# A change to a kernel

A Trainium2 kernel in raw Bass for eight cores. Each change is traced through the code before it is run; then its result is given, and at the end why.

## The inputs

From the reference program:

~~~python
kernel_name = 'mk_seq_preln_d1_jaxref_1024_888129'
def setup_inputs(seed: int = 0):
    np.random.seed(seed)
    _w = jnp.asarray
    def _L0_attn_setup():
        import jax, jax.numpy as jnp
        import numpy as np
        B, N, DIM = (2, 4096, 1024)
        H, DH, F = (16, 64, 256)
        key = jax.random.key(seed)
        ks = jax.random.split(key, 12)
        s = 1.0 / np.sqrt(DIM)
        inp = {'x': jax.random.normal(ks[0], (B, N, DIM), jnp.float32), 'Wq': jax.random.normal(ks[1], (DIM, H * DH), jnp.float32) * s, 'bq': jax.random.normal(ks[2], (H * DH,), jnp.float32) * 0.02, 'Wk': jax.random.normal(ks[3], (DIM, H * DH), jnp.float32) * s, 'bk': jax.random.normal(ks[4], (H * DH,), jnp.float32) * 0.02, 'Wv': jax.random.normal(ks[5], (DIM, H * DH), jnp.float32) * s, 'bv': jax.random.normal(ks[6], (H * DH,), jnp.float32) * 0.02, 'Wproj': jax.random.normal(ks[7], (H * DH, DIM), jnp.float32) * s, 'bproj': jax.random.normal(ks[8], (DIM,), jnp.float32) * 0.02, 'wq_feat': jax.random.normal(ks[9], (DH, F), jnp.float32) / np.sqrt(DH), 'wk_feat': jax.random.normal(ks[10], (DH, F), jnp.float32) / np.sqrt(DH)}
        return inp
    _L0_attn_in = _L0_attn_setup()
    def _L0_ffn_setup():
        import jax, jax.numpy as jnp
        import numpy as np
        D_MODEL = 1024
        D_FF = 4096
        NUM_EXPERTS = 8
        B, N = (16, 1024)
        key = jax.random.key(seed)
        ks = jax.random.split(key, 7)
        s_in = 1.0 / np.sqrt(D_MODEL)
        s_ff = 1.0 / np.sqrt(D_FF)
        return {'x': jax.random.normal(ks[0], (B, N, D_MODEL), dtype=jnp.float32), 'Wr': jax.random.uniform(ks[1], (D_MODEL, NUM_EXPERTS), jnp.float32, -s_in, s_in), 'br': jax.random.uniform(ks[2], (NUM_EXPERTS,), jnp.float32, -s_in, s_in), 'W1': jax.random.uniform(ks[3], (NUM_EXPERTS, D_MODEL, D_FF), jnp.float32, -s_in, s_in), 'b1': jax.random.uniform(ks[4], (NUM_EXPERTS, D_FF), jnp.float32, -s_in, s_in), 'W2': jax.random.uniform(ks[5], (NUM_EXPERTS, D_FF, D_MODEL), jnp.float32, -s_ff, s_ff), 'b2': jax.random.uniform(ks[6], (NUM_EXPERTS, D_MODEL), jnp.float32, -s_ff, s_ff)}
    _L0_ffn_in = _L0_ffn_setup()
    _d = {
        "L0_attn_x": _L0_attn_in["x"],
        "L0_attn_Wq": _L0_attn_in["Wq"],
        "L0_attn_bq": _L0_attn_in["bq"],
        "L0_attn_Wk": _L0_attn_in["Wk"],
        "L0_attn_bk": _L0_attn_in["bk"],
        "L0_attn_Wv": _L0_attn_in["Wv"],
        "L0_attn_bv": _L0_attn_in["bv"],
        "L0_attn_Wproj": _L0_attn_in["Wproj"],
        "L0_attn_bproj": _L0_attn_in["bproj"],
        "L0_attn_wq_feat": _L0_attn_in["wq_feat"],
        "L0_attn_wk_feat": _L0_attn_in["wk_feat"],
        "L0_ffn_Wr": _L0_ffn_in["Wr"],
        "L0_ffn_br": _L0_ffn_in["br"],
        "L0_ffn_W1": _L0_ffn_in["W1"],
        "L0_ffn_b1": _L0_ffn_in["b1"],
        "L0_ffn_W2": _L0_ffn_in["W2"],
        "L0_ffn_b2": _L0_ffn_in["b2"],
    }
    _x0 = _d["L0_attn_x"]
    _d["L0_attn_x"] = jax.random.normal(jax.random.fold_in(jax.random.key(seed), 1), (8, 8192, 1024), dtype=_x0.dtype)
    del _x0
    return _d
~~~

## The kernel

This version passes the check below. Parts that the changes do not touch are left out, as marked.

~~~python
import contextlib
import numpy as np
# ... lines 3 to 9 stand in the diff
I32 = mybir.dt.int32
AF = mybir.ActivationFunctionType
ALU = mybir.AluOpType
AXX = mybir.AxisListType.X
N_CORES = 8
SEQ = 8192
D = 1024
H = 16
FD = 256
DFF = 4096
NEXP = 8
TG = 512
NG = SEQ // TG
NSUB = SEQ // 128
NU = 8 * NG
TC = 256
NCT = SEQ // TC
# ... lines 27 to 29 left out
RING = 11
NSLOT = NU + LAG_P + 4
KB = 1024
SMALL0 = 16512
# ... lines 34 to 41 stand in the diff
F1_POS = {tf: i for i, tf in enumerate(F1_ORDER)}
F1_DONE = [max(F1_POS[(t, fc)] for fc in range(32)) + 1 for t in range(NCT)]
def build_program():
    nc = bass.Bass("TRN2", target_bir_lowering=False)
    x_d = nc.dram_tensor("x", [SEQ, D], F32, kind="ExternalInput")
    wq_d = nc.dram_tensor("wq", [D, D], F32, kind="ExternalInput")
# ... lines 48 to 63 stand in the diff
    eyef_d = nc.dram_tensor("eyef", [128, 128], F32, kind="ExternalInput")
    out_d = nc.dram_tensor("out", [SEQ, D], F32, kind="ExternalOutput")
    x1_scr = nc.dram_tensor("x1scr", [SEQ, D], F32, kind="Internal")
    xn_scr = nc.dram_tensor("xnscr", [NG, 128, 8, TG], BF16, kind="Internal")
    y_scr = nc.dram_tensor("yscr", [SEQ, D], BF16, kind="Internal")
    ds_scr = nc.dram_tensor("dsscr", [NG, H, TG], F32, kind="Internal")
    di_scr = nc.dram_tensor("discr", [NG, H, TG], F32, kind="Internal")
# ... lines 71 to 74 left out
    def small(name, shape, dt):
        n = 4 * int(np.prod(shape[1:]))
        t = at(name, shape, dt, small_at[0])
        small_at[0] += (n + 31) // 32 * 32
        assert small_at[0] <= MAIN0
        return t
    def main(name, shape, dt, kb):
        return at(name, shape, dt, MAIN0 + int(kb * KB))
    def sem(name):
        return ctx.enter_context(nc.semaphore(name))
    epscol = small("epscol", [128, 1], F32)
    eyef = small("eyef_s", [128, 128], F32)
# ... lines 87 to 109 stand in the diff
    rstdy = small("rstdy", [128, 4], F32)
    wk = main("wk_s", [128, 8, D], BF16, 0)
    wv = main("wv_s", [128, 8, D], BF16, 16)
    wq = main("wq_s", [128, 8, D], BF16, 32)
    wp = main("wp_s", [128, 8, D], BF16, 48)
    xnT = [main(f"xnT{i}", [128, 8, TG], BF16, 64 + 8 * i) for i in range(2)]
    kT = main("kT", [128, 8, TG], BF16, 80)
    v = [main(f"v{i}", [128, 4, H, 65], BF16, 88 + 8.125 * i) for i in range(2)]
    kp = [main(f"kp{i}", [128, 2, 1024], BF16, 104.25 + 4 * i) for i in range(2)]
    ctxacc = main("ctxacc", [65, H * FD], F32, 112.25)
    xa = [main(f"xa{i}", [128, D], F32, 128.25 + 4 * i) for i in range(8)]
    xn = [main(f"xn{i}", [128, 4, D], BF16, 160.25 + 8 * i) for i in range(2)]
    bvrep = main("bvrep_s", [128, D], F32, 176.25)
    dinvb = main("dinvb", [128, 8, TG], F32, 0)
    attT = [main(f"attT{i}", [128, 8, TG], BF16, 16 + 8 * i) for i in range(2)]
    qT = main("qT", [128, 8, TG], BF16, 80)
    xb = [main(f"xb{i}", [128, D], F32, 88 + 4 * i) for i in range(8)]
    wr = main("wr_s", [128, 512], F32, 120)
    qp = [main(f"qp{i}", [128, 2048], BF16, 128.25 + 4 * i) for i in range(RING)]
    y = [main(f"y{i}", [128, D], BF16, 172.25 + 2 * i) for i in range(8)]
    b0 = 188.25
    eye = main("eye", [128, 128], BF16, b0)
    wqf = main("wqf_s", [128, FD], BF16, b0 + 0.25)
    wkf = main("wkf_s", [128, FD], BF16, b0 + 0.75)
    ctxT = main("ctxT", [128, 32, 64], BF16, b0 + 1.25)
    ks = main("ks", [128, 32, 32], BF16, b0 + 5.25)
    bprep = main("bprep_s", [128, D], F32, b0 + 7.25)
# ... lines 137 to 160 stand in the diff
    s_wk = [sem(f"s_wk{i}") for i in range(2)]
    s_wv = [sem(f"s_wv{i}") for i in range(2)]
    s_wq = sem("s_wq")
    s_wp = sem("s_wp")
    s_ms = sem("s_memset")
    s_d = sem("s_dve_chain")
    s_xa = [sem(f"s_xa{i}") for i in range(8)]
    s_va = sem("s_va")
    s_ln = sem("s_ln")
    s_rstd = sem("s_rstd")
# ... lines 171 to 176 stand in the diff
    s_vmm = sem("s_vmm")
    s_vev = sem("s_vev")
    s_kf = sem("s_kf")
    s_kexp = sem("s_kexp")
# ... lines 181 to 187 left out
    s_qf = sem("s_qf")
# ... lines 189 to 209 left out
    s_rdve = sem("s_router_dve")
    s_rpe = sem("s_router_pe")
    s_idx = sem("s_idx")
    s_gb1 = sem("s_gb1")
    s_gb2 = sem("s_gb2")
    s_gw1 = [sem(f"s_gw1_{i}") for i in range(5)]
    s_gw2 = [sem(f"s_gw2_{i}") for i in range(4)]
    s_ytc = [sem(f"s_ytc{i}") for i in range(3)]
    s_x1c = [sem(f"s_x1c{i}") for i in range(3)]
    s_f1 = sem("s_f1")
    s_hev = sem("s_hev")
# ... lines 221 to 227 stand in the diff
                sp.wait_ge(s_aff, n - 7)
            sp.dma_start(out=xa[n % 8][:, :], in_=x_d[n * 128:(n + 1) * 128, :]
                         ).then_inc(s_xa[n % 8], 16)
        def load_xn(g):
            sp.wait_ge(s_xst[g % 2], 16 * (NG // 2))
            if g < 2:
                sp.wait_ge(s_vmm, 8 * (NG - 1 + g))
            else:
                sp.wait_ge(s_qmm, 8 * (g - 1))
            sp.dma_start(out=xnT[g % 2][:, :, :], in_=xn_scr[g]).then_inc(s_xnl[g % 2], 16)
# ... lines 238 to 258 stand in the diff
        for u in range(NSLOT + 1):
            if u % 4 == 1 and 0 <= (u - 5) // 4 < 2 * NG:
                hf = (u - 5) // 4
                g, r0 = hf // 2, 2 * (hf % 2)
# ... lines 263 to 269 left out
            if u % 4 == 3 and 0 <= (u - 7) // 4 < 2 * NG:
# ... lines 271 to 276 left out
                if hf == 0:
                    sp.wait_ge(s_kmm, NU)
                if hf >= 2:
                    sp.wait_ge(s_att, 4 * (hf - 1))
                for par in range(2):
                    sp.dma_start(out=dinvb[64 * par:64 * par + 64, h0 // 2:h0 // 2 + 4, :],
                                 in_=di_scr[g, h0 + par:h0 + 8:2, :].partition_broadcast(64)
                                 ).then_inc(s_dbc[hf % 2], 16)
            if u % 8 == 1 and 2 <= (u + 15) // 8 < NG:
# ... lines 286 to 304 left out
                sp.dma_start(out=y_scr[n * 128:(n + 1) * 128, :], in_=y[n % 8][:, :]
                             ).then_inc(s_yst[n % 8], 16)
            if u == 3:
                sp.wait_ge(s_cfin, 8)
# ... lines 309 to 314 stand in the diff
                    load_x1(sp, n)
        for t in range(NCT):
            if t + 3 < NCT:
                sp.wait_ge(s_f1, F1_DONE[t])
                load_yt(sp, t + 3)
            for n in (2 * t, 2 * t + 1):
                sp.wait_ge(s_oc, 2 * n + 2)
                sp.dma_start(out=out_d[n * 128:(n + 1) * 128, :], in_=x1c[n % 3][:, :]
# ... lines 323 to 328 left out
    def load_yt(sp, t):
        for n in (2 * t, 2 * t + 1):
            sp.wait_ge(s_yst[n % 8], 16 * (n // 8 + 1))
        sp.dma_start_transpose(out=ytc[t % 3][:, :, :], in_=y_scr[t * TC:(t + 1) * TC, :]
                               ).then_inc(s_ytc[t % 3], 16)
    def load_x1(sp, n):
        sp.wait_ge(s_x1st[n % 8], 16 * (n // 8 + 1))
        sp.dma_start(out=x1c[n % 3][:, :], in_=x1_scr[n * 128:(n + 1) * 128, :]
                     ).then_inc(s_x1c[n % 3], 16)
    def act_prog(act):
        n_ln = [0]
        def rstd_of(s_var, n_var, var, ln, out, s_out):
            act.wait_ge(s_var, n_var)
            act.activation(ln, var, AF.Ln, bias=epscol[:, :], scale=1.0).then_inc(s_ln, 1)
# ... lines 343 to 354 stand in the diff
                           ).then_inc(s_kev, 1)
        def k_exp(g, p):
            n = 8 * g + p
            for par in range(2):
# ... lines 359 to 361 left out
                act.activation(kp[p % 2][:, par, :], PF[par][:, :], AF.Exp).then_inc(s_kexp, 1)
        def q_ev(n):
            act.wait_ge(s_qmm, n + 1)
            act.activation(qT[:, n % 8, :], PK[:, :], AF.Identity,
                           bias=bqc[:, n % 8:n % 8 + 1], scale=1.0).then_inc(s_qev, 1)
        def q_exp(u, fc):
            act.wait_ge(s_qf, 2 * u + fc + 1)
            if fc == 0 and u >= RING:
                act.wait_ge(s_n, u - RING + 1)
# ... lines 371 to 384 stand in the diff
                elif p >= 1:
                    if p == 1:
                        act.wait_ge(s_const, 16 * N_CONST)
                    q_ev(p - 1)
                if p == 4 and g + 3 < NG:
                    rstd_a(g + 3)
        for u in range(NSLOT + 1):
            if u < NU:
                q_exp(u, 0)
            if u + LAG_Q < NU:
                q_ev(u + LAG_Q)
            if u < NU:
                q_exp(u, 1)
# ... lines 398 to 404 stand in the diff
                           scale=1.0).then_inc(s_hev, 1)
    def dve_prog(dve):
        n_d = [0]
        def mark(ins):
            n_d[0] += 1
            ins.then_inc(s_d, 1)
            return n_d[0]
        def stats_a(g, s):
            n = 4 * g + s
            dve.wait_ge(s_xa[n % 8], 16 * (n // 8 + 1))
            b = 12 * s
# ... lines 416 to 440 stand in the diff
            if g == 0:
                dve.tensor_copy(dst, PC[0:65, :]).then_inc(s_cev, 1)
            else:
# ... lines 444 to 450 stand in the diff
                              bvrep[:, half * 512:half * 512 + 512]
                              .rearrange("p (a b) -> p a b", b=64), ALU.add).then_inc(s_vev, 1)
        def c_fin(p):
            pv = PT[:, 0:260].rearrange("p (a b) -> p a b", b=65)
# ... lines 455 to 457 left out
        def att(n):
# ... lines 459 to 464 left out
            dve.tensor_tensor(attT[g % 2][:, p, :], PV[:, :], dinvb[:, p, :], ALU.mult
                              ).then_inc(s_att, 1)
        def d_add(hf):
# ... lines 468 to 470 left out
            dve.tensor_scalar(dsb[:, :], PD, 1e-6, None, ALU.add).then_inc(s_dadd, 1)
# ... lines 472 to 476 left out
        def x1_ev(w):
            n, half = w // 2, w % 2
            dve.wait_ge(s_pr, w + 1)
            if half == 0:
                dve.wait_ge(s_xbp, n + 1)
            dst = xb[n % 8][:, half * 512:half * 512 + 512]
            dve.tensor_tensor(dst, PR[w % 2], dst, ALU.add).then_inc(s_x1, 1)
        def stats_y(w):
            n, half = w // 2, w % 2
# ... lines 486 to 488 left out
            c = mark(dve.bn_stats(bsty[:, b + 6 * half:b + 6 * half + 6],
                                  xb[n % 8][:, half * 512:half * 512 + 512]))
            if half == 1:
                dve.wait_ge(s_d, c)
                dve.bn_aggr(mvy[:, 2 * s:2 * s + 2],
                            bsty[:, b:b + 12].rearrange("p (a b) -> p a b", b=6)
                            ).then_inc(s_vy, 1)
        def apply_y(n):
# ... lines 497 to 501 left out
            dve.tensor_scalar(y[n % 8][:, :], xb[n % 8][:, :], mvy[:, 2 * s:2 * s + 1],
                              rstdy[:, s:s + 1], ALU.subtract, ALU.mult).then_inc(s_yaff, 1)
        dve.memset(epscol[:, :], 1e-5).then_inc(s_ms, 1)
        for i in range(2):
            dve.memset(v[i][:, :, :, 64:65], 1.0).then_inc(s_ms, 1)
# ... lines 507 to 546 stand in the diff
                    c_fin(p - 2)
        for u in range(NSLOT + 1):
            if u == 0:
                c_acc(NG - 1, 7)
# ... lines 551 to 553 left out
            if 0 <= u - LAG_P - 1 < NU:
# ... lines 555 to 558 left out
            if u % 4 == 3 and 0 <= (u - 7) // 4 < 2 * NG:
                d_rec((u - 7) // 4)
            if 0 <= u - LAG_N < NU:
                att(u - LAG_N)
            if u % 4 == 0 and 0 <= (u - 4) // 4 < 2 * NG:
                d_add((u - 4) // 4)
            if 0 <= u - LAG_P < NU:
# ... lines 566 to 568 left out
        c = mark(dve.scalar_tensor_tensor(dsb[:, :], PT[:, :], 1.0, wr[:, :], ALU.mult,
                                          ALU.mult, accum_out=part[:, :]))
        dve.wait_ge(s_d, c)
        dve.tensor_scalar(rsum[:, :], rc[:, 16:24], part[:, :], None, ALU.mult
                          ).then_inc(s_rdve, 1)
        dve.wait_ge(s_rpe, 1)
        c = mark(dve.scalar_tensor_tensor(score[:, :], PK[:, 0:8], 1.0 / SEQ, rc[:, 0:8],
                                          ALU.mult, ALU.add))
        dve.wait_ge(s_d, c)
        c = mark(dve.reduce_max(smax[:, :], score[:, :], axis=AXX))
        dve.wait_ge(s_d, c)
        c = mark(dve.tensor_scalar(cand[:, :], score[:, :], smax[:, :], -8.0, ALU.is_ge,
                                   ALU.mult))
# ... lines 582 to 593 stand in the diff
            dve.wait_ge(s_x1c[n % 3], 16 * (n // 3 + 1))
            c = mark(dve.tensor_tensor(xt[:, :], xt[:, :], b2rep[:, :], ALU.add))
            dve.wait_ge(s_d, c)
            for half in range(2):
                dve.wait_ge(s_f2, 2 * n + half + 1)
                dst = xt[:, half * 512:half * 512 + 512]
                dve.tensor_tensor(dst, P2[2 * (n % 2) + half], dst, ALU.add).then_inc(s_oc, 1)
    def pe_prog(pe):
        def t_a(g, p):
# ... lines 603 to 618 stand in the diff
                pe.wait_ge(s_wk[p // 4], 16)
            for dc in range(8):
                i_k = pe.matmul(PK[:, :], wk[:, dc, p * 128:(p + 1) * 128],
# ... lines 622 to 630 stand in the diff
                i_v = pe.matmul(PV[:, :], xnT[g % 2][:, dc, s * 128:(s + 1) * 128],
                                wv[:, dc, half * 512:half * 512 + 512],
                                start=(dc == 0), stop=(dc == 7))
            i_v.then_inc(s_vmm, 1)
        def k_feat(g, p):
# ... lines 636 to 639 left out
            for s in range(4):
                for par in range(2):
                    i_f = pe.matmul(PF[par][:, s * 256:(s + 1) * 256],
                                    kT[64 * par:64 * par + 64, p, s * 128:(s + 1) * 128],
                                    wkf[64 * par:64 * par + 64, :], start=True, stop=True)
                    if s == 3:
                        i_f.then_inc(s_kf, 1)
        def k_ctx(g, p):
# ... lines 648 to 653 left out
            for par in range(2):
                for s in range(4):
                    i_c = pe.matmul(PC[0:65, par * 256:(par + 1) * 256],
                                    v[g % 2][:, s, 2 * p + par, :],
                                    kp[p % 2][:, par, s * 256:(s + 1) * 256],
                                    start=(s == 0), stop=(s == 3))
# ... lines 660 to 668 stand in the diff
                i_t = pe.transpose(PT[:, i * 65:(i + 1) * 65], ctxacc[:, c0:c0 + 128],
                                   eyef[0:65, 0:65])
            i_t.then_inc(s_ctf, 1)
        def q_proj(n):
# ... lines 673 to 675 left out
            if n == 0:
                pe.wait_ge(s_wq, 16)
                pe.wait_ge(s_kev, NU)
            else:
                pe.wait_ge(s_qev, n)
            for dc in range(8):
                i_q = pe.matmul(PK[:, :], wq[:, dc, p * 128:(p + 1) * 128],
                                xnT[g % 2][:, dc, :], start=(dc == 0), stop=(dc == 7))
            i_q.then_inc(s_qmm, 1)
        def q_feat(u, fc):
            if fc == 0:
                pe.wait_ge(s_qev, u + 1)
            if u == 0 and fc == 0:
                pe.wait_ge(s_kexp, 2 * NU)
            else:
                pe.wait_ge(s_qexp, 2 * u + fc)
            for par in range(2):
                i_f = pe.matmul(PF[0][:, par * 512:(par + 1) * 512],
                                wqf[64 * par:64 * par + 64, fc * 128:(fc + 1) * 128],
                                qT[64 * par:64 * par + 64, u % 8, :], start=True, stop=True)
            i_f.then_inc(s_qf, 1)
        def num(n):
            p = n % 8
            if n == 0:
                pe.wait_ge(s_cfin, 8)
                pe.wait_ge(s_vev, NU)
# ... lines 702 to 704 left out
            for fc in range(2):
                for par in range(2):
                    c0 = fc * 1024 + par * 512
                    i_n = pe.matmul(PV[64 * par:64 * par + 64, :],
                                    ctxT[:, 4 * p + 2 * par + fc, :],
                                    qp[n % RING][:, c0:c0 + 512], start=(fc == 0),
                                    stop=(fc == 1))
            i_n.then_inc(s_n, 1)
        def den(i):
# ... lines 714 to 719 left out
            for fc in range(2):
                for j in range(4):
                    pair, par = 2 * i + j // 2, j % 2
                    c0 = fc * 1024 + par * 512
                    i_d = pe.matmul(PD[32 * j:32 * j + 32, :],
                                    ks[:, 4 * (pair % 8) + 2 * par + fc, :],
                                    qp[pair % RING][:, c0:c0 + 512],
                                    start=(k == 0 and fc == 0), stop=(k == 1 and fc == 1))
            i_d.then_inc(s_dmm, 1)
        def proj(w):
            g, s, half = w // 8, (w % 8) // 2, w % 2
# ... lines 731 to 736 left out
            for dc in range(8):
                i_p = pe.matmul(PR[w % 2], attT[g % 2][:, dc, s * 128:(s + 1) * 128],
                                wp[:, dc, half * 512:half * 512 + 512],
                                start=(dc == 0), stop=(dc == 7))
            i_p.then_inc(s_pr, 1)
        def y_sum(j):
# ... lines 743 to 745 left out
            for half in range(2):
                for k in range(2):
                    r0 = 32 * (half + 2 * k)
                    i_s = pe.matmul(PT[r0:r0 + 32, :], ones32[:, :],
                                    y[(2 * j + k) % 8][:, half * 512:half * 512 + 512],
                                    start=(j == 0), stop=(j == NSUB // 2 - 1))
            i_s.then_inc(s_ysm, 1)
        pe.wait_ge(s_eye, 16)
        for p in range(8):
# ... lines 755 to 763 stand in the diff
            for p in range(8):
                k_feat(g, p)
                if g + 1 < NG:
                    k_proj(g + 1, p)
                elif p >= 1:
                    q_proj(p - 1)
                if p > 0:
                    k_ctx(g, p - 1)
                elif g > 0:
# ... lines 773 to 780 stand in the diff
                    ctx_t(p - 2)
        pe.wait_ge(s_wqf, 16)
        for u in range(NSLOT):
            if u < NU:
                q_feat(u, 0)
            if u == 0:
                k_ctx(NG - 1, 7)
# ... lines 788 to 790 left out
            if u + LAG_Q < NU:
                q_proj(u + LAG_Q)
            if u < NU:
                q_feat(u, 1)
            if 0 <= u - LAG_N < NU:
                num(u - LAG_N)
            if u % 2 == 0 and 2 <= u < NU + 2:
                den((u - 2) // 2)
            if 0 <= u - LAG_P < NU:
                proj(u - LAG_P)
            w = u - LAG_P - 7
            if w >= 0 and w % 4 == 0 and w // 4 < NSUB // 2:
                y_sum(w // 4)
# ... lines 804 to 817 stand in the diff
            st, half = k // 2, k % 2
            for fc in range(fc0, fc1):
                i_f = pe.matmul(P2[k], hb[t % 3][:, fc, st * 128:(st + 1) * 128],
                                w2[fc][:, half * 512:half * 512 + 512],
                                start=(fc == 0), stop=(fc == 31))
# ... lines 823 to 829 stand in the diff
                for fc in range(c0 // 128, (c0 + cw) // 128):
                    f1(t, fc)
# ... lines 832 to 842 stand in the diff
                    f2(t, k, 0, 32)
            if t + 3 < NCT:
                pe.wait_ge(s_ytc[t % 3], 16 * ((t + 3) // 3 + 1))
# ... lines 846 to 863 stand in the diff
        for n in range(NSUB):
            pool.wait_ge(s_xb[n % 8], 16 * (n // 8 + 1))
# ... lines 866 to 895 stand in the diff
        block.vector(dve_prog)
        block.tensor(pe_prog)
        block.gpsimd(pool_prog)
# ... lines 899 to 905 left out
def _stage_inputs(L0_attn_x, L0_attn_Wq, L0_attn_bq, L0_attn_Wk, L0_attn_bk, L0_attn_Wv,
                  L0_attn_bv, L0_attn_Wproj, L0_attn_bproj, L0_attn_wq_feat,
                  L0_attn_wk_feat, L0_ffn_Wr, L0_ffn_br, L0_ffn_W1, L0_ffn_b1,
                  L0_ffn_W2, L0_ffn_b2):
    f32 = np.float32
    def c(a):
        return np.ascontiguousarray(np.asarray(a, dtype=f32))
    def rows(a):
        return np.ascontiguousarray(np.broadcast_to(c(a).reshape(1, -1), (128, a.size)))
    x = c(L0_attn_x)
    wqf = np.ascontiguousarray(np.concatenate([c(L0_attn_wq_feat)] * 2, axis=0))
    wkf = np.ascontiguousarray(np.concatenate([c(L0_attn_wk_feat)] * 2, axis=0))
    eyebf = np.eye(128, dtype=np.float32).astype(ml_dtypes.bfloat16)
    eyef = np.eye(128, dtype=f32)
    wrt = c(L0_ffn_Wr).T
    wr = np.zeros((4, 32, 512), dtype=f32)
# ... lines 922 to 942 stand in the diff
    }
    in_maps = []
    for core in range(N_CORES):
        m = dict(common)
        m["x"] = np.ascontiguousarray(x[core])
        in_maps.append(m)
    return in_maps
def kernel(**inputs):
# ... lines 951 to 953 left out
    out = np.stack([np.asarray(r["out"], dtype=np.float32) for r in res.results], axis=0)
    return out
~~~

## The check

Each version is built for the chip and then run in the instruction-level simulator with its race detector on. The run must end, and the outputs must be finite and agree with the reference within bounds. A version can fail by a data race, a semaphore race, a deadlock, NaN or inf, wrong values, a read of memory that it has not written, or a refusal by the build. The simulator fills memory that was never written with NaN and refuses most reads of bytes that still belong to an earlier tile.

## Change 1, to the kernel above

~~~diff
--- before.py
+++ after.py
@@ -3,7 +3,6 @@
 import ml_dtypes
 import concourse.bass as bass
 import concourse.mybir as mybir
-from concourse.bass import IndirectOffsetOnAxis
 from concourse.bass_utils import run_bass_kernel_spmd
 F32 = mybir.dt.float32
 BF16 = mybir.dt.bfloat16
@@ -34,8 +33,7 @@
 MAIN0 = 20352
 MAIN_END = MAIN0 + 204 * KB
 W1_BLOCKS = [(0, 512), (512, 512), (1024, 1024), (2048, 1024), (3072, 1024)]
-W1_OFF = [0, 8, 16, 24, 48, 56, 76, 84]
-W2_OFF = [92 + 2 * i for i in range(18)] + [176 + 2 * i for i in range(14)]
+W2_BLOCKS = [(0, 8), (8, 18), (18, 25), (25, 32)]
 F1_ORDER = [(t, fc) for c0, cw in W1_BLOCKS for t in range(3)
             for fc in range(c0 // 128, (c0 + cw) // 128)]
 F1_ORDER += [(t, fc) for t in range(3, NCT) for fc in range(32)]
@@ -48,16 +46,15 @@
     wk_d = nc.dram_tensor("wk", [D, D], F32, kind="ExternalInput")
     wv_d = nc.dram_tensor("wv", [D, D], F32, kind="ExternalInput")
     wp_d = nc.dram_tensor("wp", [D, D], F32, kind="ExternalInput")
-    bq_d = nc.dram_tensor("bq", [D], F32, kind="ExternalInput")
-    bk_d = nc.dram_tensor("bk", [D], F32, kind="ExternalInput")
+    bc_d = nc.dram_tensor("bcols", [128, 16], F32, kind="ExternalInput")
     bvr_d = nc.dram_tensor("bvrep", [128, D], F32, kind="ExternalInput")
     bpr_d = nc.dram_tensor("bprep", [128, D], F32, kind="ExternalInput")
     wqf_d = nc.dram_tensor("wqf", [128, FD], F32, kind="ExternalInput")
     wkf_d = nc.dram_tensor("wkf", [128, FD], F32, kind="ExternalInput")
     wr_d = nc.dram_tensor("wr", [128, 512], F32, kind="ExternalInput")
-    rc_d = nc.dram_tensor("rconst", [128, 40], F32, kind="ExternalInput")
+    rc_d = nc.dram_tensor("rconst", [128, 24], F32, kind="ExternalInput")
     w1_d = nc.dram_tensor("w1", [NEXP * D, DFF], F32, kind="ExternalInput")
-    b1_d = nc.dram_tensor("b1", [NEXP * 32, 128], F32, kind="ExternalInput")
+    b1_d = nc.dram_tensor("b1", [NEXP * 128, 32], F32, kind="ExternalInput")
     w2_d = nc.dram_tensor("w2", [NEXP * DFF, D], F32, kind="ExternalInput")
     b2_d = nc.dram_tensor("b2", [NEXP, D], F32, kind="ExternalInput")
     eye_d = nc.dram_tensor("eyebf", [128, 128], BF16, kind="ExternalInput")
@@ -87,23 +84,22 @@
     ones128 = small("ones128", [128, 128], F32)
     part = small("part", [128, 1], F32)
     ones32 = small("ones32", [128, 32], BF16)
-    rc = small("rconst_s", [128, 40], F32)
+    rc = small("rconst_s", [128, 24], F32)
     rsum = small("rsum", [128, 8], F32)
     score = small("score", [128, 8], F32)
     cand = small("cand", [128, 8], F32)
     cand2 = small("cand2", [128, 8], F32)
     smax = small("smax", [128, 1], F32)
     esel = small("esel", [128, 1], F32)
-    idxf = small("idxf", [128, 8], F32)
-    idxi = small("idxi", [128, 8], I32)
-    b1g = small("b1g", [32, 128], F32)
+    eseli = small("eseli", [128, 1], I32)
     b1selT = small("b1selT", [128, 32], F32)
-    bqc = small("bqc", [128, 8], F32)
-    bkc = small("bkc", [128, 8], F32)
+    bcols = small("bcols_s", [128, 16], F32)
+    bkc, bqc = bcols[:, 0:8], bcols[:, 8:16]
+    warm = small("warm", [128, 1], F32)
     bst = small("bst", [128, 48], F32)
-    mv = small("mv", [128, 8], F32)
-    lnv = small("lnv", [128, 4], F32)
-    rstd = small("rstd", [128, 4], F32)
+    mv = [small(f"mv{i}", [128, 8], F32) for i in range(2)]
+    lnv = [small(f"lnv{i}", [128, 4], F32) for i in range(2)]
+    rstd = [small(f"rstd{i}", [128, 4], F32) for i in range(2)]
     bsty = small("bsty", [128, 48], F32)
     mvy = small("mvy", [128, 8], F32)
     lnvy = small("lnvy", [128, 4], F32)
@@ -137,24 +133,27 @@
     dsb = main("dsb", [128, TG], F32, b0 + 11.25)
     dre = main("dre", [64, 64], F32, b0 + 13.25)
     drr = main("drr", [64, 64], F32, b0 + 13.5)
-    ytc = [main(f"ytc{i}", [128, 8, TC], BF16, 32 + 4 * i) for i in range(3)]
-    b2rep = main("b2rep", [128, D], F32, 44)
-    x1c = [main(f"x1c{i}", [128, D], F32, 64 + 4 * i) for i in range(3)]
-    w1 = [main(f"w1_{i}", [128, DFF], BF16, o) for i, o in enumerate(W1_OFF)]
-    w2 = [main(f"w2_{i}", [128, D], BF16, o) for i, o in enumerate(W2_OFF)]
+    w1 = main("w1_s", [128, 8, DFF], BF16, 0)
+    ytc = [main(f"ytc{i}", [128, 8, TC], BF16, 64 + 4 * i) for i in range(3)]
+    x1c = [main(f"x1c{i}", [128, D], F32, 76 + 4 * i) for i in range(3)]
+    b2rep = main("b2rep", [128, D], F32, 88)
+    w2a = main("w2a", [128, 18, D], BF16, 92)
+    w2b = main("w2b", [128, 14, D], BF16, 176)
+    w2 = [w2a[:, i, :] for i in range(18)] + [w2b[:, i, :] for i in range(14)]
     hb = [main(f"hb{i}", [128, 32, TC], BF16, 128 + 16 * i) for i in range(3)]
     PF = [ctx.enter_context(nc.psum_tensor(f"pf{i}", [128, 1024], F32)) for i in range(2)]
     PK = ctx.enter_context(nc.psum_tensor("pk", [128, 512], F32))
     PV = ctx.enter_context(nc.psum_tensor("pv", [128, 512], F32))
     PC = ctx.enter_context(nc.psum_tensor("pc", [128, 512], F32))
     PT = ctx.enter_context(nc.psum_tensor("pt", [128, 512], F32))
-    PTb = PT[:, :].bitcast(BF16)
+    PTb = [b.bitcast(BF16) for b in (PT[:, :], PC[:, :], PF[1][:, 0:512], PF[1][:, 512:1024])]
     PD = PF[1][:, 0:512]
     PR = [PC[:, :], PF[1][:, 512:1024]]
     P1 = [PF[0][:, 0:256], PF[0][:, 512:768], PF[1][:, 0:256], PF[1][:, 512:768]]
     P2 = [PK[:, :], PV[:, :], PC[:, :], PT[:, :]]
     s_eye = sem("s_eye")
-    s_bk = sem("s_bk")
+    s_bc = sem("s_bcols")
+    s_bv = sem("s_bv")
     s_const = sem("s_const")
     s_wkf = sem("s_wkf")
     s_wqf = sem("s_wqf")
@@ -171,6 +170,7 @@
     s_aff = sem("s_aff")
     s_tp = sem("s_tp")
     s_tev = sem("s_tev")
+    s_xtr = [sem(f"s_xtr{i}") for i in range(2)]
     s_xst = [sem(f"s_xst{i}") for i in range(2)]
     s_kmm = sem("s_kmm")
     s_kev = sem("s_kev")
@@ -221,7 +221,7 @@
     s_f2 = sem("s_f2")
     s_oc = sem("s_oc")
     s_ost = [sem(f"s_ost{i}") for i in range(3)]
-    N_CONST = 5
+    N_CONST = 3
     def sp_prog(sp):
         def load_xa(n):
             if n >= 8:
@@ -238,21 +238,33 @@
         sp.dma_start(out=eye[:, :], in_=eye_d[:, :]).then_inc(s_eye, 16)
         for n in range(4):
             load_xa(n)
-        sp.dma_start(out=bkc[:, :], in_=bk_d.rearrange("(c p) -> p c", p=128),
-                     allow_slow_non_contiguous=True).then_inc(s_bk, 16)
+        sp.dma_start(out=bcols[:, :], in_=bc_d[:, :]).then_inc(s_bc, 16)
+        sp.wait_ge(s_wk[1], 16)
+        sp.dma_start(out=bvrep[:, :], in_=bvr_d[:, :]).then_inc(s_bv, 16)
         for n in range(4, 8):
             load_xa(n)
-        sp.dma_start(out=bvrep[:, :], in_=bvr_d[:, :]).then_inc(s_const, 16)
+        sp.wait_ge(s_wv[1], 16)
+        for n in range(8, 16):
+            load_xa(n)
         sp.dma_start(out=bprep[:, :], in_=bpr_d[:, :]).then_inc(s_const, 16)
         sp.dma_start(out=eyef[:, :], in_=eyef_d[:, :]).then_inc(s_const, 16)
         sp.dma_start(out=rc[:, :], in_=rc_d[:, :]).then_inc(s_const, 16)
-        sp.dma_start(out=bqc[:, :], in_=bq_d.rearrange("(c p) -> p c", p=128),
-                     allow_slow_non_contiguous=True).then_inc(s_const, 16)
         for g in range(NG):
-            if g + 2 < NG:
+            if 4 <= g + 2 < NG:
                 for s in range(4):
                     load_xa(4 * (g + 2) + s)
-            sp.wait_ge(s_tev, 8 * (g + 1))
+            if g < 2:
+                sp.wait_ge(s_tev, 8 * (g + 1))
+            else:
+                for s in range(4):
+                    sp.wait_ge(s_aff, 4 * g + s + 1)
+                    if s == 0:
+                        sp.wait_ge(s_kmm, 8 * (g - 1))
+                        sp.wait_ge(s_vmm, 8 * (g - 1))
+                        sp.wait_ge(s_xst[g % 2], 16 * (g // 2))
+                    sp.dma_start_transpose(out=xnT[g % 2][:, :, s * 128:(s + 1) * 128],
+                                           in_=xn[g % 2][:, s, :]).then_inc(s_xtr[g % 2], 16)
+                sp.wait_ge(s_xtr[g % 2], 64 * (g // 2))
             sp.dma_start(out=xn_scr[g], in_=xnT[g % 2][:, :, :]).then_inc(s_xst[g % 2], 16)
         load_xn(0)
         load_xn(1)
@@ -309,6 +321,7 @@
                 sp.dma_start(out=wr[:, :], in_=wr_d[:, :]).then_inc(s_wr, 16)
             if u == NU + 4:
                 sp.wait_ge(s_qmm, NU)
+                sp.wait_ge(s_qf, 2 * NU)
                 for t in range(3):
                     load_yt(sp, t)
                 for n in range(3):
@@ -343,12 +356,23 @@
             n_ln[0] += 1
             act.wait_ge(s_ln, n_ln[0])
             act.activation(out, ln, AF.Exp, bias=0.0, scale=-0.5).then_inc(s_out, 1)
+        def rstd_0(s):
+            rstd_of(s_va, s + 1, mv[0][:, 2 * s + 1:2 * s + 2], lnv[0][:, s:s + 1],
+                    rstd[0][:, s:s + 1],
+                    s_rstd)
         def rstd_a(g):
-            rstd_of(s_va, 4 * (g + 1), mv[:, 1:8:2], lnv[:, 0:4], rstd[:, 0:4], s_rstd)
+            rstd_of(s_va, 4 * (g + 1), mv[g % 2][:, 1:8:2], lnv[g % 2][:, 0:4],
+                    rstd[g % 2][:, 0:4], s_rstd)
         def rstd_y(j):
             s = 2 * (j % 2)
             rstd_of(s_vy, 2 * (j + 1), mvy[:, 2 * s + 1:2 * s + 4:2], lnvy[:, s:s + 2],
                     rstdy[:, s:s + 2], s_rstdy)
+        def t_ev(g, p):
+            n, s, half = 8 * g + p, p // 2, p % 2
+            act.wait_ge(s_tp, n + 1)
+            act.activation(xnT[g][:, 4 * half:4 * half + 4, s * 128:(s + 1) * 128],
+                           PTb[n % 4][:, 0:512].rearrange("p (c t) -> p c t", t=128),
+                           AF.Copy).then_inc(s_tev, 1)
         def k_ev(g, p):
             act.wait_ge(s_kmm, 8 * g + p + 1)
             act.activation(kT[:, p, :], PK[:, :], AF.Identity, bias=bkc[:, p:p + 1], scale=1.0
@@ -371,14 +395,21 @@
             act.activation(qp[u % RING][:, fc * 1024:(fc + 1) * 1024], PF[0][:, :], AF.Exp
                            ).then_inc(s_qexp, 1)
         act.wait_ge(s_ms, 1)
-        rstd_a(0)
-        rstd_a(1)
-        act.wait_ge(s_bk, 16)
+        act.activation(warm[:, :], epscol[:, :], AF.Ln, bias=epscol[:, :], scale=1.0)
+        for s in range(4):
+            rstd_0(s)
+        for p in range(8):
+            t_ev(0, p)
+        act.wait_ge(s_bc, 16)
         for p in range(8):
             k_ev(0, p)
-        rstd_a(2)
+        rstd_a(1)
+        for p in range(8):
+            t_ev(1, p)
         for g in range(NG):
             for p in range(8):
+                if g == 0 and p == 1:
+                    rstd_a(2)
                 k_exp(g, p)
                 if g + 1 < NG:
                     k_ev(g + 1, p)
@@ -398,7 +429,7 @@
             w = u - LAG_P - 4
             if w >= 0 and w % 4 == 0 and w < NU:
                 rstd_y(w // 4)
-        act.wait_ge(s_rdve, 3)
+        act.wait_ge(s_gb1, 16)
         for n, (t, fc) in enumerate(F1_ORDER):
             act.wait_ge(s_f1, n + 1)
             act.activation(hb[t % 3][:, fc, :], P1[n % 4], AF.Relu, bias=b1selT[:, fc:fc + 1],
@@ -416,25 +447,21 @@
             dve.bn_stats(bst[:, b:b + 6], xa[n % 8][:, 0:512])
             c = mark(dve.bn_stats(bst[:, b + 6:b + 12], xa[n % 8][:, 512:1024]))
             dve.wait_ge(s_d, c)
-            dve.bn_aggr(mv[:, 2 * s:2 * s + 2],
+            dve.bn_aggr(mv[g % 2][:, 2 * s:2 * s + 2],
                         bst[:, b:b + 12].rearrange("p (a b) -> p a b", b=6)
                         ).then_inc(s_va, 1)
         def apply_a(g, s):
             n = 4 * g + s
-            if s == 0:
-                dve.wait_ge(s_rstd, g + 1)
-            if g >= 2:
+            if g == 0:
+                dve.wait_ge(s_rstd, s + 1)
+            elif s == 0:
+                dve.wait_ge(s_rstd, g + 4)
+            if g in (2, 3):
                 dve.wait_ge(s_tp, 8 * (g - 2) + 2 * s + 2)
-            dve.tensor_scalar(xn[g % 2][:, s, :], xa[n % 8][:, :], mv[:, 2 * s:2 * s + 1],
-                              rstd[:, s:s + 1], ALU.subtract, ALU.mult).then_inc(s_aff, 1)
-        def t_ev(g, p):
-            n, s, half = 8 * g + p, p // 2, p % 2
-            dve.wait_ge(s_tp, n + 1)
-            if g >= 2 and p == 0:
-                dve.wait_ge(s_xst[g % 2], 16 * (g // 2))
-            dve.tensor_copy(xnT[g % 2][:, 4 * half:4 * half + 4, s * 128:(s + 1) * 128],
-                            PTb[:, 0:512]
-                            .rearrange("p (c t) -> p c t", t=128)).then_inc(s_tev, 1)
+            elif g >= 4 and s == 0:
+                dve.wait_ge(s_xtr[g % 2], 64 * (g // 2 - 1))
+            dve.tensor_scalar(xn[g % 2][:, s, :], xa[n % 8][:, :],
+                              mv[g % 2][:, 2 * s:2 * s + 1], rstd[g % 2][:, s:s + 1], ALU.subtract, ALU.mult).then_inc(s_aff, 1)
         def c_acc(g, p):
             dst = ctxacc[:, p * 512:(p + 1) * 512]
             dve.wait_ge(s_ctx, 8 * g + p + 1)
@@ -444,7 +471,9 @@
                 dve.wait_ge(s_cev, 8 * (g - 1) + p + 1)
                 dve.tensor_tensor(dst, PC[0:65, :], dst, ALU.add).then_inc(s_cev, 1)
         def v_ev(g, p):
-            s, half = p // 2, p % 2
+            s, half = p % 4, p // 4
+            if g == 0 and p == 0:
+                dve.wait_ge(s_bv, 16)
             dve.wait_ge(s_vmm, 8 * g + p + 1)
             dve.tensor_tensor(v[g % 2][:, s, half * 8:half * 8 + 8, 0:64],
                               PV[:, :].rearrange("p (a b) -> p a b", b=64),
@@ -507,40 +536,34 @@
         dve.memset(ks[:, :, :], 0.0).then_inc(s_ms, 1)
         dve.memset(ones128[:, :], 1.0).then_inc(s_ms, 1)
         dve.memset(ones32[:, :], 1.0).then_inc(s_ms, 1)
-        for s in range(4):
+        stats_a(0, 0)
+        for s in range(1, 4):
             stats_a(0, s)
-        for s in range(4):
-            apply_a(0, s)
-        for p in range(8):
-            t_ev(0, p)
+            apply_a(0, s - 1)
+        apply_a(0, 3)
         for s in range(4):
             stats_a(1, s)
         for s in range(4):
             apply_a(1, s)
         for p in range(8):
-            t_ev(1, p)
-        dve.wait_ge(s_const, 16 * N_CONST)
-        for s in range(4):
-            stats_a(2, s)
-        for p in range(8):
             v_ev(0, p)
             if p >= 4:
-                apply_a(2, p - 4)
+                stats_a(2, p - 4)
         for g in range(NG):
             for p in range(8):
-                if g + 3 < NG:
-                    if p < 4:
-                        stats_a(g + 3, p)
-                    else:
-                        apply_a(g + 3, p - 4)
                 if p > 0:
                     c_acc(g, p - 1)
                 elif g > 0:
                     c_acc(g - 1, 7)
                 if g + 1 < NG:
                     v_ev(g + 1, p)
-                if g + 2 < NG:
-                    t_ev(g + 2, p)
+                if g == 0 and 1 <= p < 5:
+                    apply_a(2, p - 1)
+                if g + 3 < NG:
+                    if p < 4:
+                        stats_a(g + 3, p)
+                    else:
+                        apply_a(g + 3, p - 4)
                 if g == NG - 1 and p >= 2:
                     if p == 2:
                         dve.wait_ge(s_ms, 5)
@@ -582,12 +605,7 @@
         dve.wait_ge(s_d, c)
         c = mark(dve.tensor_tensor(cand2[:, :], cand[:, :], rc[:, 8:16], ALU.add))
         dve.wait_ge(s_d, c)
-        c = mark(dve.tensor_reduce(esel[:, :], cand2[:, :], AXX, ALU.min))
-        dve.wait_ge(s_d, c)
-        dve.scalar_tensor_tensor(idxf[:, :], rc[:, 24:32], esel[:, :], rc[:, 32:40], ALU.mult,
-                                 ALU.add).then_inc(s_rdve, 1)
-        dve.wait_ge(s_rpe, 2)
-        dve.tensor_copy(b1selT[:, :], PV[:, 0:32]).then_inc(s_rdve, 1)
+        dve.tensor_reduce(esel[:, :], cand2[:, :], AXX, ALU.min).then_inc(s_rdve, 1)
         dve.wait_ge(s_gb2, 16)
         for n in range(NSUB):
             xt = x1c[n % 3]
@@ -603,16 +621,18 @@
             n, s, half = 8 * g + p, p // 2, p % 2
             if half == 0:
                 pe.wait_ge(s_aff, 4 * g + s + 1)
-            if n >= 1:
-                pe.wait_ge(s_tev, n)
+            if n >= 4:
+                pe.wait_ge(s_tev, n - 3)
             for c in range(4):
                 c0 = (4 * half + c) * 128
-                i_t = pe.transpose(PTb[:, c * 128:(c + 1) * 128],
+                i_t = pe.transpose(PTb[n % 4][:, c * 128:(c + 1) * 128],
                                    xn[g % 2][:, s, c0:c0 + 128], eye[:, :])
             i_t.then_inc(s_tp, 1)
         def k_proj(g, p):
-            if p == 0:
+            if p == 0 and g < 2:
                 pe.wait_ge(s_tev, 8 * (g + 1))
+            elif p == 0:
+                pe.wait_ge(s_xtr[g % 2], 64 * (g // 2))
             if 8 * g + p >= 1:
                 pe.wait_ge(s_kev, 8 * g + p)
             if g == 0 and p % 4 == 0:
@@ -622,9 +642,9 @@
                                 xnT[g % 2][:, dc, :], start=(dc == 0), stop=(dc == 7))
             i_k.then_inc(s_kmm, 1)
         def v_proj(g, p):
-            s, half = p // 2, p % 2
-            if g == 0 and p < 2:
-                pe.wait_ge(s_wv[p], 16)
+            s, half = p % 4, p // 4
+            if g == 0 and s == 0:
+                pe.wait_ge(s_wv[half], 16)
             if 8 * g + p >= 1:
                 pe.wait_ge(s_vev, 8 * g + p)
             for dc in range(8):
@@ -660,9 +680,7 @@
             i_c.then_inc(s_ctx, 1)
         def ctx_t(p):
             pe.wait_ge(s_cev, 8 * (NG - 1) + p + 1)
-            if p == 0:
-                pe.wait_ge(s_tev, NU)
-            else:
+            if p >= 1:
                 pe.wait_ge(s_cfin, p)
             for i in range(4):
                 c0 = p * 512 + i * 128
@@ -755,9 +773,10 @@
             t_a(0, p)
         for p in range(8):
             k_proj(0, p)
+        for p in range(8):
             t_a(1, p)
-        for p in range(8):
             v_proj(0, p)
+        pe.wait_ge(s_tev, 16)
         pe.wait_ge(s_wkf, 16)
         pe.wait_ge(s_ms, 3)
         for g in range(NG):
@@ -773,8 +792,6 @@
                     k_ctx(g - 1, 7)
                 if g + 1 < NG:
                     v_proj(g + 1, p)
-                if g + 2 < NG:
-                    t_a(g + 2, p)
                 if g == NG - 1 and p >= 2:
                     if p == 2:
                         pe.wait_ge(s_const, 16 * N_CONST)
@@ -804,14 +821,12 @@
         pe.wait_ge(s_rdve, 1)
         pe.matmul(PK[:, 0:8], ones128[:, :], rsum[:, :], start=True, stop=True
                   ).then_inc(s_rpe, 1)
-        pe.wait_ge(s_gb1, 16)
-        pe.transpose(PV[:, 0:32], b1g[:, :], eyef[0:32, 0:32]).then_inc(s_rpe, 1)
         def f1(t, fc):
             n = F1_POS[(t, fc)]
             if n >= 4:
                 pe.wait_ge(s_hev, n - 3)
             for dc in range(8):
-                i_f = pe.matmul(P1[n % 4], w1[dc][:, fc * 128:(fc + 1) * 128],
+                i_f = pe.matmul(P1[n % 4], w1[:, dc, fc * 128:(fc + 1) * 128],
                                 ytc[t % 3][:, dc, :], start=(dc == 0), stop=(dc == 7))
             i_f.then_inc(s_f1, 1)
         def f2(t, k, fc0, fc1):
@@ -823,7 +838,7 @@
             if fc1 == 32:
                 i_f.then_inc(s_f2, 1)
         for b, (c0, cw) in enumerate(W1_BLOCKS):
-            pe.wait_ge(s_gw1[b], 16 * 8)
+            pe.wait_ge(s_gw1[b], 16)
             for t in range(3):
                 if b == 0:
                     pe.wait_ge(s_ytc[t], 16)
@@ -832,11 +847,10 @@
         for t in range(NCT):
             pe.wait_ge(s_hev, F1_DONE[t])
             if t == 0:
-                pe.wait_ge(s_rdve, 3)
-                for q in range(4):
-                    pe.wait_ge(s_gw2[q], 16 * 8)
+                for q, (f0, f1e) in enumerate(W2_BLOCKS):
+                    pe.wait_ge(s_gw2[q], 16)
                     for k in range(4):
-                        f2(0, k, 8 * q, 8 * q + 8)
+                        f2(0, k, f0, f1e)
             else:
                 for k in range(4):
                     pe.wait_ge(s_oc, 4 * (t - 1) + k + 1)
@@ -846,18 +860,21 @@
                 for fc in range(32):
                     f1(t + 3, fc)
     def pool_prog(pool):
+        pool.wait_ge(s_xa[1], 16)
         for i in range(2):
             pool.dma_start(out=wk[:, :, i * 512:(i + 1) * 512],
                            in_=wk_d.rearrange("(dc p) c -> p dc c", p=128)
                            [:, :, i * 512:(i + 1) * 512]).then_inc(s_wk[i], 16)
+        pool.dma_start(out=wkf[:, :], in_=wkf_d[:, :]).then_inc(s_wkf, 16)
         for i in range(2):
             pool.dma_start(out=wv[:, :, i * 512:(i + 1) * 512],
                            in_=wv_d.rearrange("(dc p) c -> p dc c", p=128)
                            [:, :, i * 512:(i + 1) * 512]).then_inc(s_wv[i], 16)
-        pool.dma_start(out=wkf[:, :], in_=wkf_d[:, :]).then_inc(s_wkf, 16)
         pool.dma_start(out=wqf[:, :], in_=wqf_d[:, :]).then_inc(s_wqf, 16)
+        pool.wait_ge(s_kmm, 32)
         pool.dma_start(out=wq[:, :, :], in_=wq_d.rearrange("(dc p) c -> p dc c", p=128)
                        ).then_inc(s_wq, 16)
+        pool.wait_ge(s_kmm, 48)
         pool.dma_start(out=wp[:, :, :], in_=wp_d.rearrange("(dc p) c -> p dc c", p=128)
                        ).then_inc(s_wp, 16)
         pool.wait_ge(s_const, 16 * N_CONST)
@@ -866,30 +883,29 @@
             pool.tensor_tensor(xb[n % 8][:, :], xb[n % 8][:, :], bprep[:, :], ALU.add
                                ).then_inc(s_xbp, 1)
         pool.wait_ge(s_rdve, 2)
-        pool.tensor_copy(idxi[:, :], idxf[:, :]).then_inc(s_idx, 1)
+        pool.tensor_copy(eseli[:, :], esel[:, :]).then_inc(s_idx, 1)
         pool.wait_ge(s_idx, 1)
-        pool.indirect_dma_start(out=b1g[:, :], out_offset=None, in_=b1_d[:, :],
-                                in_offset=IndirectOffsetOnAxis(ap=idxi[0:32, 3:4], axis=0)
-                                ).then_inc(s_gb1, 16)
+        e = pool.value_load(eseli[0:1, 0:1])
+        pool.dma_start(out=b1selT[:, :],
+                       in_=b1_d.rearrange("(e p) f -> p e f", p=128)[:, bass.ds(e, 1), :]
+                       ).then_inc(s_gb1, 16)
         for i in range(8):
             pool.wait_ge(s_x1st[i], 16 * (NSUB // 8))
+        w1_src = w1_d.rearrange("(k p) f -> p k f", p=128)
+        w2_src = w2_d.rearrange("(k p) c -> p k c", p=128)
         for b, (c0, cw) in enumerate(W1_BLOCKS):
-            view = w1_d.rearrange("r (b c) -> (r b) c", c=cw)
-            col = 0 if cw == 512 else 1
-            for dc in range(8):
-                pool.indirect_dma_start(
-                    out=w1[dc][:, c0:c0 + cw], out_offset=None, in_=view,
-                    in_offset=IndirectOffsetOnAxis(ap=idxi[:, col:col + 1], axis=0),
-                    element_offset=dc * 128 * DFF + c0).then_inc(s_gw1[b], 16)
-        pool.indirect_dma_start(out=b2rep[:, :], out_offset=None, in_=b2_d[:, :],
-                                in_offset=IndirectOffsetOnAxis(ap=idxi[:, 4:5], axis=0)
-                                ).then_inc(s_gb2, 16)
+            pool.dma_start(out=w1[:, :, c0:c0 + cw],
+                           in_=w1_src[:, bass.ds(e * 8, 8), c0:c0 + cw]
+                           ).then_inc(s_gw1[b], 16)
+        pool.dma_start(out=b2rep[:, :],
+                       in_=b2_d[bass.ds(e, 1), :].partition_broadcast(128)
+                       ).then_inc(s_gb2, 16)
         for i in range(8):
             pool.wait_ge(s_yst[i], 16 * (NSUB // 8))
-        for fc in range(32):
-            pool.indirect_dma_start(out=w2[fc][:, :], out_offset=None, in_=w2_d[:, :],
-                                    in_offset=IndirectOffsetOnAxis(ap=idxi[:, 2:3], axis=0),
-                                    element_offset=fc * 128 * D).then_inc(s_gw2[fc // 8], 16)
+        for q, (f0, f1e) in enumerate(W2_BLOCKS):
+            dst = w2a[:, f0:f1e, :] if f1e <= 18 else w2b[:, f0 - 18:f1e - 18, :]
+            pool.dma_start(out=dst, in_=w2_src[:, bass.ds(e * 32 + f0, f1e - f0), :]
+                           ).then_inc(s_gw2[q], 16)
     with nc.Block() as block:
         block.sync(sp_prog)
         block.scalar(act_prog)
@@ -922,21 +938,20 @@
     for j in range(4):
         wr[j, 0:NEXP] = wrt[:, (j % 2) * 512:(j % 2) * 512 + 512]
     wr = wr.reshape(128, 512)
-    rconst = np.zeros((128, 40), dtype=f32)
+    rconst = np.zeros((128, 24), dtype=f32)
     rconst[:, 0:8] = c(L0_ffn_br)[None, :]
     rconst[:, 8:16] = np.arange(8, dtype=f32)[None, :] + 8.0
-    rconst[:, 24:29] = np.array([8.0 * D, 4.0 * D, DFF, 32.0, 1.0], dtype=f32)[None, :]
-    rconst[:, 32:36] = (np.arange(128, dtype=f32)[:, None]
-                        * np.array([8.0, 4.0, 1.0, 1.0], dtype=f32)[None, :])
     for j in range(4):
         rconst[32 * j:32 * j + NEXP, 16:24] = np.eye(NEXP, dtype=f32)
     common = {
         "wq": c(L0_attn_Wq), "wk": c(L0_attn_Wk), "wv": c(L0_attn_Wv),
-        "wp": c(L0_attn_Wproj), "bq": c(L0_attn_bq), "bk": c(L0_attn_bk),
+        "wp": c(L0_attn_Wproj), "bcols": np.ascontiguousarray(np.concatenate(
+            [c(L0_attn_bk).reshape(8, 128).T, c(L0_attn_bq).reshape(8, 128).T], axis=1)),
         "bvrep": rows(L0_attn_bv), "bprep": rows(L0_attn_bproj),
         "wqf": wqf, "wkf": wkf, "wr": wr, "rconst": rconst,
         "w1": c(L0_ffn_W1).reshape(NEXP * D, DFF),
-        "b1": c(L0_ffn_b1).reshape(NEXP * 32, 128),
+        "b1": np.ascontiguousarray(c(L0_ffn_b1).reshape(NEXP, 32, 128).transpose(0, 2, 1)
+                                   ).reshape(NEXP * 128, 32),
         "w2": c(L0_ffn_W2).reshape(NEXP * DFF, D),
         "b2": c(L0_ffn_b2).reshape(NEXP, D),
         "eyebf": eyebf, "eyef": eyef,
~~~

### Trace

1. Inventory, in diff order.
- Constants: `W2_BLOCKS` replaces the offset tables. Inputs: `bcols` [128,16], `rconst` [128,24], `b1` as [1024,32].
- Small tiles: `eseli`, `bcols`, `warm`; `mv`, `lnv`, `rstd` doubled.
- Main tiles: `w1` at 0, `ytc` at 64, `x1c` at 76, `b2rep` at 88, `w2a` at 92, `w2b` at 176.
- PSUM: `PTb` becomes four banks: PT, PC and both halves of PF[1].
- Semaphores: `s_bc`, `s_bv`, `s_xtr[2]`; `N_CONST` 3.
- SP: new load order; DMA transposes for g>=2; extra `s_qf` wait.
- ACT: `warm`, `rstd_0`, `t_ev`; its tail waits on `s_gb1`.
- DVE: no `t_ev`; new order; `v_ev` halves remapped; shorter router.
- PE: four-bank `t_a`; `v_proj` remap; no b1 transpose; fewer waits.
- Pool: gated weight loads; register-indexed expert loads. Host: matching layouts.

2. Small space, in bytes: epscol 32, eyef 512, ones128 512, part 32, ones32 128, rc 96, six 32-byte router tiles 192, eseli 32, b1selT 128, bcols 64, warm 32, bst 192, mv/lnv/rstd 192, bsty 192, mvy/lnvy/rstdy 96. The total is 2432, against 20352-16512 = 3840. It fits. Main space: w1 0-64, ytc 64-76, x1c 76-88, b2rep 88-92, w2a 92-128, hb 128-176, w2b 176-204, disjoint and ending on the 204 KiB limit.

3. Statistics start. ACT runs `rstd_0(0..3)` on `s_va` 1..4 and raises `s_rstd` to 4. DVE does stats(0,1), then apply(0,0) on `s_rstd` 1, up to apply(0,3) on 4. Group 1 waits for 1+4 = 5 and group 2 for 6, which match one increment per `rstd_a`. Could `stats_a(3,1)` spoil apply(2,*) now that they interleave? They use mv[1] and mv[0]. rstd[0] is next written by `rstd_a(4)`, whose `s_va` 20 follows apply(2,3) on DVE.

4. First transposes. `t_a(0,0..3)` fills PT, PC and the two PF[1] banks; n=4 waits `s_tev` 1, n=15 waits 12. PE then runs k_proj(0), t_a(1), v_proj(0) and `pe.wait_ge(s_tev, 16)` before k_feat touches PF[1] or k_ctx touches PC. ACT reads bf16 from PSUM, which is legal. Is there a cycle? ACT runs k_ev(0), then `rstd_a(1)` (`s_va` 8, from DVE without any PE input), and then t_ev(1). PE k_proj(0) needs only `s_tev` 8, wk and k_ev. None.

5. Startup loads. Pool waits `s_xa[1]` 16, already queued by SP. SP waits `s_wk[1]` and `s_wv[1]`, which Pool issues without needing SP again. xa 8..15 wait `s_aff` 1..8, supplied by groups 0 and 1 from xa 0..7. Pool's `s_kmm` 32 and 48 come from k_proj through group 5, which reads no wq or wp.

6. Group 2 on SP. `load_xa(16..19)` waits `s_aff` 9..12, supplied by apply(2,0..3) in DVE's g=0, p=1..4. Apply(2,0) needs `s_rstd` 6; ACT gives it at g=0, p=1 before k_exp(0,1). DVE first passes c_acc(0,0) and v_ev(1,1), which need k_feat(0,1) and k_proj(1,1); these rest on k_exp(0,0) and k_ev(1,0), both before `rstd_a(2)`. No loop forms.

7. Overwriting xnT[0] at g=2: the transposes wait `s_kmm` 8, `s_vmm` 8 and `s_xst[0]` 16, so the group 0 readers and the store are finished. k_proj(2,0) waits `s_xtr[0]` 64, the full count of four DMAs. A middle trip, g=8: kmm and vmm 56 (groups 0..6), xst 64, then xtr 256. The last, g=15: kmm 112, xst[1] 112, xtr[1] 512. Counts from two rounds cannot mix, because SP waits for each full round before the next.

8. Overwriting xn: apply(2) and apply(3) wait `s_tp` for the PE readers. Apply(4,0) waits `s_xtr[0]` 64; apply(15,0) waits `s_xtr[1]` 64*6 = 384, which is groups 3..13. These are the DMA readers of that buffer. Apply(g+2) runs in DVE's loop g-1, while transposes of g need only PE's loop g-3 and apply(g); no circular wait. In phase B qp covers xn and xa, but PE's k_proj(14) and k_proj(15) have waited the final `s_xtr` values and ACT follows PE.

9. The transpose operand: 2-byte, SBUF destination, 128 partitions, 256-byte offsets, issued by SP. The Trainium skill's page "DMA: Bandwidth & Descriptors" requires 2-byte data, an SBUF destination, a partition count in multiples of 16 and 32-byte alignment; these hold. It also warns against two transposing streams; only SP transposes here. Output [128,8,128] from [128,1024] has the form that `load_yt` already uses, though the source is now SBUF.

10. Removed `s_const` wait on DVE: bvrep is now covered by `s_bv` 16. rc is read in the router; PE waits `s_const` 48 before ctx_t, and the later DVE router depends on PE work after it. bqc travels in bcols, and ACT has waited `s_bc`. The order is carried transitively.

11. `v_proj` with s=p%4, half=p//4 waits `s_wv[0]` at p=0 and `s_wv[1]` at p=4; `v_ev` uses the same map. The exact `s_vev` wait in k_ctx is left out, so its strength cannot be read here.

12. Tail buffers. ytc and x1c cover xnT and qT (64-88): SP waits `s_qmm` NU and `s_qf` 2*NU. By slot NU+4 SP has issued the last dinvb load (u=NU+3, hf=31), so PE can reach that q_feat. w1 covers dinvb, attT, wq and wp; all x1 stores done implies their readers are done. b2rep covers xb[0], read by apply_y as well as the x1 store: Pool's `s_rdve` 2 follows the y sums, which need all y tiles. w2b is loaded after every y store.

13. Router. `s_rpe` reaches 1 and `s_rdve` 2, as waited. esel is min(i+8-8 at the maximum), an exact small integer; Pool copies it to int32, waits `s_idx`, and loads e. Does dropping PE's `s_rdve` 3 expose PK or PT? PE waits `s_gw1[0]`, issued by Pool after `s_rdve` 2, which follows DVE's reads of both.

14. Expert addressing. w1 block index e*8+dc, w2 index e*32+fc, b1 row e*128+p holding b1[e, f*128+p]: each matches the host layout. W2 blocks 8,10,7,7 total 32; the (18,25) block goes to w2b 0..7. Each `s_gw` gets one increment of 16, as waited.

15. Shapes: b1selT [128,32] receives [128,1,32], and b2rep [128,1024] probably receives [128,1,1024]. The element orders agree; whether the builder accepts a unit dimension is not settled by printed text. The same holds for bounds on e from `value_load`.

16. Weighing: no data race, cycle or stale operand follows from the printed lines. The riskiest new access is the SBUF-to-SBUF transpose into xnT, closed by the kmm/vmm/xst waits and by PE's wait on `s_xtr`. What remains is a possible build refusal over unit dimensions or the transpose source. The forecast is a pass.

Verdict before the run: it passes the check (chance of passing: 76 in 100).

### Result

The version passed the check. It also gave the right result on a Trainium2 chip.

## Why change 1 passed

A near version failed with a data race:

~~~text
RaceCondition: Single-core race (core 0)
WRITE(mv_60) without proper synchronization with prior op READ(mv_60) which is Activation instruction #39, but this WRITE is only synchronized with Activation instructions through #35.
Prior Instruction I-1829 : ACT Activation out=[dt.float32@lnv_61_set:[[4, 128], [1, 4]]] in=[dt.float32@mv_60_set+1:[[8, 128], [2, 4]], dt.float32@epscol_43_set:[[1, 128], [1, 1]], 1, 0] func=ActivationFunctionType.Ln  update:S[s_ln]++1
Current Instruction I-5923 : DVE BNStatsAggregate out=[dt.float32@mv_60_set:[[8, 128], [1, 2]]] in=[dt.float32@bst_59_set:[[48, 128], [1, 12]]]  update:S[s_va]++1
~~~

From that version to this one:

~~~diff
--- before.py
+++ after.py
@@ -98,7 +98,7 @@
     warm = small("warm", [128, 1], F32)
     bst = small("bst", [128, 48], F32)
-    mv = small("mv", [128, 8], F32)
-    lnv = small("lnv", [128, 4], F32)
-    rstd = small("rstd", [128, 4], F32)
+    mv = [small(f"mv{i}", [128, 8], F32) for i in range(2)]
+    lnv = [small(f"lnv{i}", [128, 4], F32) for i in range(2)]
+    rstd = [small(f"rstd{i}", [128, 4], F32) for i in range(2)]
     bsty = small("bsty", [128, 48], F32)
     mvy = small("mvy", [128, 8], F32)
@@ -358,8 +358,10 @@
             act.activation(out, ln, AF.Exp, bias=0.0, scale=-0.5).then_inc(s_out, 1)
         def rstd_0(s):
-            rstd_of(s_va, s + 1, mv[:, 2 * s + 1:2 * s + 2], lnv[:, s:s + 1], rstd[:, s:s + 1],
+            rstd_of(s_va, s + 1, mv[0][:, 2 * s + 1:2 * s + 2], lnv[0][:, s:s + 1],
+                    rstd[0][:, s:s + 1],
                     s_rstd)
         def rstd_a(g):
-            rstd_of(s_va, 4 * (g + 1), mv[:, 1:8:2], lnv[:, 0:4], rstd[:, 0:4], s_rstd)
+            rstd_of(s_va, 4 * (g + 1), mv[g % 2][:, 1:8:2], lnv[g % 2][:, 0:4],
+                    rstd[g % 2][:, 0:4], s_rstd)
         def rstd_y(j):
             s = 2 * (j % 2)
@@ -446,5 +448,5 @@
             c = mark(dve.bn_stats(bst[:, b + 6:b + 12], xa[n % 8][:, 512:1024]))
             dve.wait_ge(s_d, c)
-            dve.bn_aggr(mv[:, 2 * s:2 * s + 2],
+            dve.bn_aggr(mv[g % 2][:, 2 * s:2 * s + 2],
                         bst[:, b:b + 12].rearrange("p (a b) -> p a b", b=6)
                         ).then_inc(s_va, 1)
@@ -459,6 +461,6 @@
             elif g >= 4 and s == 0:
                 dve.wait_ge(s_xtr[g % 2], 64 * (g // 2 - 1))
-            dve.tensor_scalar(xn[g % 2][:, s, :], xa[n % 8][:, :], mv[:, 2 * s:2 * s + 1],
-                              rstd[:, s:s + 1], ALU.subtract, ALU.mult).then_inc(s_aff, 1)
+            dve.tensor_scalar(xn[g % 2][:, s, :], xa[n % 8][:, :],
+                              mv[g % 2][:, 2 * s:2 * s + 1], rstd[g % 2][:, s:s + 1], ALU.subtract, ALU.mult).then_inc(s_aff, 1)
         def c_acc(g, p):
             dst = ctxacc[:, p * 512:(p + 1) * 512]
~~~

The easiest place to break is the layer-norm statistics. In DVE's loop at g=0, `stats_a(3, 0)` runs at p=0, before `apply_a(2, 0)` at p=1, and ACT issues `rstd_a(2)` only at g=0, p=1. `mv[g % 2]` sends group 3 to `mv[1]`, while group 2's Ln and apply read `mv[0]`.

The near version had one `mv`. Counting ACT activations: `warm` 1, `rstd_0` to 9, `t_ev(0)` to 17, `k_ev(0)` to 25, `rstd_a(1)` to 27, `t_ev(1)` to 35, two in `k_exp(0,0)` to 37, `k_ev(1,0)` 38. So #39 is the Ln of `rstd_a(2)`. The writer with column 0 is `stats_a(3, 0)`, ordered only through #35: its chain goes back through `v_ev(1,0)` and PE's `pe.wait_ge(s_tev, 16)`. The mean read by `apply_a(2, 0)` would also already be group 3's.

Two copies suffice: `stats_a(4, 0)` comes at g=1, after `apply_a(2, 3)` at g=0, p=4, which follows the `s_rstd` 6 wait. `rstd` needed doubling too: `rstd_a(3)` may run at `s_va` 16, reached at p=3, before `apply_a(2, 3)`. The rule is in the code: no semaphore orders the later group's write after the earlier group's reads. The message confirms it for `mv`.

The trace in hindsight. Step 3 decided it: it asked whether group 3's statistics spoil group 2's and closed this with "They use mv[1] and mv[0]", also covering `rstd[0]`. One step is false. Step 7 says "The last, g=15: kmm 112, xst[1] 112, xtr[1] 512"; the wait is 64 * (15 // 2) = 448, and seven groups (3 to 15, odd) of four DMAs give 448. Step 2's total of 2432 is right, and its list, `ones32` with 128 bytes included, adds up to it. Step 11 rested on left-out waits, as did part of step 6 through `k_feat` and `k_ctx`. The pass settles the doubts of step 15 on unit dimensions and `value_load`, and step 9's on the SBUF transpose source. Step 16 named the transpose as riskiest, not the statistics.

To carry over. When a change moves a later group's statistics ahead of an earlier group's normalisation, list every write and read of the shared mean, variance and rstd tiles in both engines' orders, and check that the number of copies covers the groups in flight.
